# A change to a kernel

A Trainium2 kernel in Tile. Each change is traced through the code before it is run; then its result is given, and at the end why.

## The inputs

From the reference program:

~~~python
kernel_name = 'mk_prb_d2_jaxref_r8_9703f1'
~~~

The reference program's inputs, by name, type and shape:

~~~text
L0_attn_x: float32 [4, 256, 512]
L0_attn_Wq_d: float32 [512, 12]
L0_attn_bq_d: float32 [12]
L0_attn_W_qk: float32 [12, 128]
L0_attn_b_qk: float32 [128]
L0_attn_Wkv_d: float32 [512, 4]
L0_attn_bkv_d: float32 [4]
L0_attn_Wv_u: float32 [4, 512]
L0_attn_bv_u: float32 [512]
L0_attn_Wo: float32 [512, 512]
L0_attn_bo: float32 [512]
L0_ffn_W_gate: float16 [1792, 512]
L0_ffn_W_up: float16 [1792, 512]
L0_ffn_W_down: float16 [512, 1792]
L1_attn_in_proj_w: float32 [512, 2048]
L1_attn_conv_w: float32 [1024, 4]
L1_attn_conv_b: float32 [1024]
L1_attn_x_proj_w: float32 [64, 1024]
L1_attn_dt_proj_w: float32 [1024, 32]
L1_attn_dt_bias: float32 [1024]
L1_attn_A_log: float32 [1024, 16]
L1_attn_D_param: float32 [1024]
L1_attn_out_proj_w: float32 [512, 1024]
L1_attn_dt_ln_w: float32 [32]
L1_attn_B_ln_w: float32 [16]
L1_attn_C_ln_w: float32 [16]
L1_ffn_base_W: float32 [512, 512]
L1_ffn_router_W: float32 [8, 512]
L1_ffn_lora_A: float32 [8, 512, 16]
L1_ffn_lora_B: float32 [8, 16, 512]
~~~

## The kernel

This version passes the check below. Parts that the changes do not touch are left out, as marked.

~~~python
from contextlib import ExitStack
import concourse.bass as bass
import concourse.tile as tile
from concourse import mybir
from concourse._compat import with_exitstack
F16 = mybir.dt.float16
F32 = mybir.dt.float32
F32R = mybir.dt.float32r
AF = mybir.ActivationFunctionType
ALU = mybir.AluOpType
AX = mybir.AxisListType
PSUM = bass.MemoryType.PSUM
DRAM = bass.MemoryType.DRAM
P = 128
B, S, D = 4, 256, 512
T = B * S
NTB = T // P
HC = D // P
NH, KVL, QL = 32, 4, 12
M = 1792
MC = M // P
DIN, NST, KC, RK = 1024, 16, 4, 32
DC = DIN // P
NE, LR = 8, 16
NG = 4
LN_EPS = 1e-5
RMS_EPS = 1e-6
C_ID, C_REP, C_MK, C_MQ, C_REV, C_BLK, C_END = 0, 128, 256, 260, 264, 280, 344
V_CW, V_CB, V_DB, V_AL, V_D, V_END = 0, 4, 5, 6, 22, 23
@with_exitstack
def block_kernel(
    ctx: ExitStack,
# ... lines 33 to 43 left out
    inx_d: bass.AP,
    inz_d: bass.AP,
    vec_d: bass.AP,
    xp_d: bass.AP,
    dtw_d: bass.AP,
    lnw_d: bass.AP,
    ow_d: bass.AP,
    base_d: bass.AP,
    rl_d: bass.AP,
    lb_d: bass.AP,
    out_d: bass.AP,
):
    nc = tc.nc
    mm = nc.tensor.matmul
    keep = ctx.enter_context(tc.tile_pool(name="keep", bufs=1))
    x = keep.tile([P, NTB, D], F32, name="x")
    for tb in range(NTB):
        (nc.sync if tb % 2 == 0 else nc.scalar).dma_start(
            x[:, tb, :], x_d[tb * P : (tb + 1) * P, :]
        )
    cst = keep.tile([P, C_END], F32, name="cst")
    nc.sync.dma_start(cst, cst_d)
    ident = cst[:, C_ID : C_ID + P]
    rep = cst[:, C_REP : C_REP + P]
    eps = keep.tile([P, 2], F32, name="eps")
    nc.vector.memset(eps[:, 0:1], LN_EPS)
    nc.vector.memset(eps[:, 1:2], RMS_EPS)
    def layernorm_T(tbs, pool, psum, dst, bufs, split=None):
        n = len(tbs)
        mv = pool.tile([P, n, 2], F32, tag="ln_mv", name="mv", bufs=2)
        for i, tb in enumerate(tbs):
            st = pool.tile([P, 6], F32, tag="ln_st", name="st", bufs=2)
            nc.vector.bn_stats(st, x[:, tb, :])
            nc.vector.bn_aggr(mv[:, i, :], st)
        rs = pool.tile([P, n], F32, tag="ln_rs", name="rs", bufs=2)
        nc.scalar.activation(rs, mv[:, :, 1], AF.Sqrt, bias=eps[:, 0:1])
        nc.vector.reciprocal(rs, rs)
        for i, tb in enumerate(tbs):
            xn = pool.tile([P, D], F32, tag="ln_xn", name="xn", bufs=bufs)
            nc.vector.tensor_scalar(
                xn, x[:, tb, :], mv[:, i, 0:1], rs[:, i : i + 1], ALU.subtract, ALU.mult
            )
            pt = psum.tile([P, HC, P], F32, tag="mm", name="pt")
            for hc in range(HC):
                nc.tensor.transpose(pt[:, hc, :], xn[:, hc * P : (hc + 1) * P], ident)
            out = dst[:, :, i * P : (i + 1) * P]
            if i % 2 == 0:
                nc.vector.tensor_copy(out, pt)
            else:
                nc.scalar.copy(out, pt)
            if split is not None:
                hi, lo = (t[:, :, i * P : (i + 1) * P] for t in split)
# ... lines 96 to 103 stand in the diff
    ap1 = att.enter_context(tc.tile_pool(name="att", bufs=1, side="right"))
    wlat = ap1.tile([P, HC, QL + P], F32, name="wlat")
    nc.sync.dma_start(wlat, wlat_d)
    wqk = ap1.tile([QL, 1 + 2 * P], F32, name="wqk")
    nc.sync.dma_start(wqk, wqk_d)
    blat = ap1.tile([P, 3], F32, name="blat")
    nc.sync.dma_start(blat, blat_d)
    mat = l0.enter_context(tc.tile_pool(name="mat", bufs=1))
    m_att = mat.tile([P, 2, D], F32, name="m_att")
    with tc.tile_pool(name="fold", bufs=1) as fold:
        wvt = fold.tile([P, 4, P], F32, name="wvt")
        nc.scalar.dma_start(wvt, wvt_d)
        wo = fold.tile([P, 4, D], F32, name="wo")
        nc.scalar.dma_start(wo, wo_d)
        bo = fold.tile([1, D + P], F32, name="bo")
        nc.sync.dma_start(bo, bo_d)
        for hf in range(2):
            pm = psmm.tile([P, D], F32, tag="mm", name="pm")
            for c in range(2):
                mm(pm, lhsT=wvt[:, 2 * hf + c, :], rhs=wo[:, 2 * hf + c, :],
                   start=(c == 0), stop=(c == 1 and hf == 1))
# ... lines 125 to 132 stand in the diff
    nc.gpsimd.memset(zk, 0.0)
    mpl2 = []
    for i in range(2):
        t = ap1.tile([P, 2, 2, 4, 4, 8], F32, name=f"mpl{i}")
        nc.gpsimd.memset(t, 0.0)
        mpl2.append(t)
    def latents(th):
        tok = slice(th * 512, (th + 1) * 512)
        xnT = ap1.tile([P, HC, 512], F32, tag="xnT", name="xnT")
        xs = tuple(
            ffn.tile([P, HC, 512], F32R, tag=f"x{n}", name=f"x{n}") for n in ("hi", "lo")
        )
        layernorm_T(range(4 * th, 4 * th + 4), ap1, psmm, xnT, 2, xs)
        pc = psmm.tile([P, 512], F32, tag="mm", name="pc")
        for hc in range(HC):
            mm(pc[:QL, :], lhsT=wlat[:, hc, 0:QL], rhs=xnT[:, hc, :],
               start=(hc == 0), stop=(hc == HC - 1))
        cq = ap1.tile([QL, 512], F32, tag="cq", name="cq", bufs=2)
        nc.scalar.activation(cq, pc[:QL, :], AF.Identity, bias=wqk[:, 0:1])
        pk = psmm.tile([P, 512], F32, tag="mm", name="pk")
        for hc in range(HC):
            mm(pk, lhsT=wlat[:, hc, QL:], rhs=xnT[:, hc, :],
               start=(hc == 0), stop=(hc == HC - 1))
        nc.scalar.activation(kT[:, tok], pk, AF.Identity, bias=blat[:, 2:3])
        for hf in range(2):
            pq = psmm.tile([P, 512], F32, tag="mm", name="pq")
            mm(pq, lhsT=wqk[:, 1 + hf * P : 1 + (hf + 1) * P], rhs=cq, start=True, stop=True)
            nc.vector.tensor_scalar(
                q8[:, hf, tok], pq, blat[:, hf : hf + 1], 1.0 / KVL**0.5, ALU.add, ALU.mult
            )
        pz = psmm.tile([P, 4, 8], F32, tag="mm", name="pz")
        for i in range(4):
            nc.tensor.transpose(
                pz[:, i, :], kT[0:8, th * 512 + i * P : th * 512 + (i + 1) * P], ident[0:8, 0:8]
            )
        nc.vector.tensor_copy(zk[:, 4 * th : 4 * th + 4, 24:32], pz)
        return xs
    def scores_max(b):
        kbd = ap1.tile([P, 4, S], F32, tag="kbd", name="kbd")
        for h4 in range(4):
            nc.vector.tensor_scalar_mul(
                kbd[:, h4, :], kT[:, b * S : (b + 1) * S], cst[:, C_MK + h4 : C_MK + h4 + 1]
            )
        mpl = mpl2[b % 2]
        for qb in range(2):
            q0 = b * S + qb * P
            for hf in range(2):
                for gp in range(2):
                    for hp in range(2):
                        sc = pssc.tile([P, 2, 512], F32, tag="sc", name="sc")
                        for j in range(2):
                            r0 = 32 * (2 * gp + j)
                            mm(sc[:, j, :], lhsT=q8[r0 : r0 + 32, hf, q0 : q0 + P],
                               rhs=kbd[r0 : r0 + 32, 2 * hp : 2 * hp + 2, :],
                               start=True, stop=True)
                        nc.vector.tensor_reduce(
                            mpl[:, qb, hf, 2 * gp : 2 * gp + 2, 2 * hp : 2 * hp + 2, 4],
                            sc.rearrange("p j (h k) -> p j h k", h=2), AX.X, ALU.max,
                        )
        return mpl
    def attend(b, mpl):
        pm = psmm.tile([P, 2, S], F32, tag="mm", name="pmT")
        for hf in range(2):
            for qb in range(2):
                nc.tensor.transpose(
                    pm[:, hf, qb * P : (qb + 1) * P],
                    mpl[:, qb, hf].rearrange("p g h r -> p (g h r)"), ident,
                )
        qm = ap1.tile([P, 2, S], F32, tag="qm", name="qm", bufs=1)
        nc.vector.tensor_tensor(qm, pm, q8[:, :, b * S : (b + 1) * S], ALU.add)
        qbd = []
        for hf in range(2):
            t = ap1.tile([P, 4, S], F32, tag="qbd", name="qbd", bufs=2)
            for h4 in range(4):
                nc.vector.tensor_scalar_mul(
                    t[:, h4, :], qm[:, hf, :], cst[:, C_MQ + h4 : C_MQ + h4 + 1]
                )
            qbd.append(t)
        av = psav.tile([P, 2, S], F32, tag="av", name="av")
        def weighted(hf, gp, c, hp, pe):
            for j in range(2):
                r0 = 32 * (2 * gp + j)
                for i in range(2):
                    h4 = 2 * hp + i
                    mm(av[r0 : r0 + 32, hf, :],
                       lhsT=zk[:, 2 * b + c, 24 - 8 * h4 : 56 - 8 * h4],
                       rhs=pe[:, j, i * S : (i + 1) * S],
                       start=(c == 0 and h4 == 0), stop=(c == 1 and h4 == 3))
        last = None
        for hf in range(2):
            for gp in range(2):
                for c in range(2):
                    for hp in range(2):
                        sc = pssc.tile([P, 2, 512], F32, tag="sc", name="scT")
                        k0 = b * S + c * P
                        for j in range(2):
                            r0 = 32 * (2 * gp + j)
                            mm(sc[:, j, :], lhsT=kT[r0 : r0 + 32, k0 : k0 + P],
                               rhs=qbd[hf][r0 : r0 + 32, 2 * hp : 2 * hp + 2, :],
                               start=True, stop=True)
                        pe = ap1.tile([P, 2, 512], F32, tag="pe", name="pe", bufs=2)
                        nc.scalar.activation(pe, sc, AF.Exp)
                        if last is not None:
                            weighted(*last)
                        last = (hf, gp, c, hp, pe)
        weighted(*last)
        return av
    def normalize(b, av, o8n):
        o8 = ap1.tile([P, 2, S], F32, tag="o8", name="o8")
        nc.scalar.copy(o8, av)
        pd = psmm.tile([P, 2, S], F32, tag="mm", name="pden")
        mm(pd.rearrange("p a b -> p (a b)"), lhsT=rep, rhs=o8.rearrange("p a b -> p (a b)"),
           start=True, stop=True)
        rd = ap1.tile([P, 2, S], F32, tag="rd", name="rd")
        nc.vector.reciprocal(rd, pd)
        nc.vector.tensor_tensor(o8n[:, :, (b % 2) * S : (b % 2 + 1) * S], o8, rd, ALU.mult)
    def gate_up(th, m, xs, hs):
        wgu = []
        for k in range(2):
            t = ffn.tile([P, HC, P], F32R, tag="wgu", name="wgu", bufs=5)
            nc.gpsimd.dma_start(t, wgu_d[m, :, k])
            wgu.append(t)
        if th == 0 and m % 2 == 1:
            nc.gpsimd.dma_start(wd[:, m - 1 : m + 1, :], wd_d[:, m - 1 : m + 1, :])
        def product(k, name):
            ps = psmm.tile([P, 512], F32, tag="mm", name=name)
            for hc in range(HC):
                for j in range(2):
                    mm(ps, lhsT=wgu[k][:, hc, :], rhs=xs[j][:, hc, :],
                       start=(hc == 0 and j == 0), stop=(hc == HC - 1 and j == 1))
            return ps
        pg = product(0, "pg")
        g = ffn.tile([P, 512], F32, tag="g", name="g", bufs=2)
        nc.scalar.activation(g, pg, AF.Silu)
        pu = product(1, "pu")
# ... lines 268 to 275 stand in the diff
                mm(po, lhsT=o8n[:, hf, i * P : (i + 1) * P], rhs=m_att[:, hf, :],
                   start=(hf == 0), stop=False)
            for m in range(MC):
                for j in range(2):
                    mm(po, lhsT=hs[j][:, m, i * P : (i + 1) * P], rhs=wd[:, m, :],
                       start=False, stop=(m == MC - 1 and j == 1))
# ... lines 282 to 290 stand in the diff
            mpl = scores_max(b)
            for _ in range(2):
                gate_up(th, m, xs, hs)
                m += 1
            av = attend(b, mpl)
            for _ in range(3):
                gate_up(th, m, xs, hs)
                m += 1
            normalize(b, av, o8n)
            for _ in range(2):
# ... lines 301 to 489 stand in the diff
        nc.vector.reciprocal(m2, m2)
        nc.vector.scalar_tensor_tensor(sel, sel, 2.0, over(m2), ALU.mult, ALU.mult)
# ... lines 492 to 554 stand in the diff
        return np.zeros(shape, np.float32)
    def chunked(w, n=P):
        return w.reshape(-1, n, w.shape[1]).transpose(1, 0, 2)
    row = np.arange(P)
    hh, r, h4 = row // 8, row % 8, (row // 8) % 4
    cst = f32((P, C_END))
    cst[:, C_ID : C_ID + P] = np.eye(P)
    cst[:, C_REP : C_REP + P] = (r[:, None] == 4) & (hh[:, None] == hh[None, :])
    mask = h4[:, None] == np.arange(4)[None, :]
    cst[:, C_MK : C_MK + 4] = mask
    cst[:, C_MQ : C_MQ + 4] = np.where(r[:, None] == 4, -1.0, 1.0) * mask
    cst[:, C_REV : C_REV + 2 * NE] = np.tile(np.arange(NE, 0, -1), 2)[None, :]
    for a, z in ((0, RK), (RK, RK + NST), (RK + NST, RK + 2 * NST)):
        cst[a:z, C_BLK + a : C_BLK + z] = 1.0 / (z - a)
    wlat = f32((D, QL + P))
    wlat[:, :QL] = i["L0_attn_Wq_d"]
    wqk = f32((QL, 1 + 2 * P))
    wqk[:, 0] = i["L0_attn_bq_d"]
    blat = f32((P, 3))
    w4 = i["L0_attn_W_qk"].reshape(QL, 2, 16, KVL)
    b4 = i["L0_attn_b_qk"].reshape(2, 16, KVL)
    for k in range(KVL):
        wlat[:, QL + k :: 8] = i["L0_attn_Wkv_d"][:, k : k + 1]
        wqk[:, 1 + k :: 8] = w4[:, :, :, k].reshape(QL, 32)
        blat[k::8, 0:2] = b4[:, :, k].T
        blat[k::8, 2] = i["L0_attn_bkv_d"][k]
    blat[4::8, 2] = 1.0
    blat[5::8, 2] = 1.0
    wvt = f32((NH, 16, 16, 8))
    wv = i["L0_attn_Wv_u"].reshape(KVL, NH, 16)
    for h in range(NH):
        wvt[h, :, h % 16, :KVL] = wv[:, h, :].T
        wvt[h, :, h % 16, KVL] = i["L0_attn_bv_u"][h * 16 : (h + 1) * 16]
    bo = f32((1, D + P))
    bo[0, :D] = i["L0_attn_bo"]
    bo[0, D + 5] = 1.0
    wgu = np.stack([i["L0_ffn_W_gate"], i["L0_ffn_W_up"]])
    wgu = wgu.reshape(2, MC, P, HC, P).transpose(1, 4, 0, 3, 2)
    w_in = i["L1_attn_in_proj_w"].reshape(HC, P, 2, DC, P).transpose(2, 1, 3, 0, 4)
    vec = np.concatenate(
        [i["L1_attn_conv_w"], i["L1_attn_conv_b"][:, None], i["L1_attn_dt_bias"][:, None],
         i["L1_attn_A_log"], i["L1_attn_D_param"][:, None]], axis=1,
    )
    lora_a = i["L1_ffn_lora_A"].transpose(1, 0, 2).reshape(D, NE * LR)
    return {
        "x": i["L0_attn_x"].reshape(T, D),
        "cst": cst,
        "wlat": chunked(wlat),
        "wqk": wqk,
        "blat": blat,
        "wvt": wvt.reshape(4, P, P).transpose(1, 0, 2),
# ... lines 606 to 608 left out
        "wd": chunked(i["L0_ffn_W_down"].T),
        "inx": w_in[0],
        "inz": w_in[1],
        "vec": chunked(vec),
        "xp": chunked(i["L1_attn_x_proj_w"].T),
        "dtw": i["L1_attn_dt_proj_w"].T,
        "lnw": np.concatenate(
            [i["L1_attn_dt_ln_w"], i["L1_attn_B_ln_w"], i["L1_attn_C_ln_w"]]
        )[:, None],
        "ow": chunked(i["L1_attn_out_proj_w"].T),
        "base": chunked(i["L1_ffn_base_W"].T),
        "rl": chunked(np.concatenate([i["L1_ffn_router_W"].T, lora_a], axis=1)),
        "lb": i["L1_ffn_lora_B"].reshape(NE * LR, D),
    }
def kernel(**inputs):
# ... lines 624 to 629 left out
    for name, a in laid.items():
        a = np.ascontiguousarray(a)
        arrays[f"in_{name}"] = a
        args.append(
            nc.dram_tensor(f"in_{name}", a.shape, mybir.dt.from_np(a.dtype), kind="ExternalInput").ap()
        )
    args.append(nc.dram_tensor("out_0", (T, D), F32, kind="ExternalOutput").ap())
# ... lines 637 to 639 left out
    return r.results[0]["out_0"].reshape(B, S, D)
~~~

## The check

Each version is built for the chip and then run in the instruction-level simulator with its race detector on. The run must end, and the outputs must be finite and agree with the reference within bounds. A version can fail by a data race, a semaphore race, a deadlock, NaN or inf, wrong values, a read of memory that it has not written, or a refusal by the build. The simulator fills memory that was never written with NaN and refuses most reads of bytes that still belong to an earlier tile. Tile gives a tile its slot at its first write; tiles of one tag take their slots in the order in which the code first writes them, while other ready work may be reordered; a deadlock over slots is found when the kernel is built. The race detector takes semaphore waits and drains, with what follows from them, as order. Queue order serves between TensorE's matmuls and transposes, except in the row-tile case below; on another engine it does not order a compute instruction's write after an earlier compute instruction's read, whatever the distance. It also counts as data races, when nothing orders them, two engines on one PSUM bank and 32-partition quadrant, reads included; two matmuls from different row tiles of one tiling mode into one bank and quadrant; and two Pool instructions in which different Q7 cores both read or both write the same 16 partitions, the cores being counted from each operand's start partition. A wait on an engine's compute instruction covers its earlier compute instructions. Most reads of SBUF or PSUM bytes last written under another tensor's name are refused, padding included.

## Change 1, to the kernel above

~~~diff
--- before.py
+++ after.py
@@ -96,8 +96,8 @@
                 nc.scalar.copy(hi, pt)
                 nc.vector.tensor_tensor(lo, pt, hi.bitcast(F32), ALU.subtract)
     l0 = ctx.enter_context(ExitStack())
+    psmm = ctx.enter_context(tc.tile_pool(name="psmm", bufs=3, space=PSUM))
     ps0 = ExitStack()
-    psmm = ps0.enter_context(tc.tile_pool(name="psmm", bufs=3, space=PSUM))
     pssc = ps0.enter_context(tc.tile_pool(name="pssc", bufs=2, space=PSUM))
     psav = ps0.enter_context(tc.tile_pool(name="psav", bufs=1, space=PSUM))
     att = ExitStack()
@@ -125,8 +125,9 @@
             if hf == 0:
                 mm(pm, lhsT=bo[:, D : D + P], rhs=bo[:, 0:D], start=False, stop=True)
             nc.vector.tensor_copy(m_att[:, hf, :], pm)
-    ffn = l0.enter_context(tc.tile_pool(name="ffn", bufs=1))
-    wd = ffn.tile([P, MC, D], F32R, name="wd")
+    hid = l0.enter_context(tc.tile_pool(name="hid", bufs=1))
+    wd = hid.tile([P, MC, D], F32R, name="wd")
+    ffn = att.enter_context(tc.tile_pool(name="ffn", bufs=1))
     kT = ap1.tile([P, T], F32, name="kT")
     q8 = ap1.tile([P, 2, T], F32, name="q8")
     zk = ap1.tile([P, NTB, 56], F32, name="zk")
@@ -268,8 +269,8 @@
         nc.vector.tensor_tensor(g, g, pu, ALU.mult)
         nc.gpsimd.tensor_copy(hs[0][:, m, :], g)
         nc.vector.tensor_tensor(hs[1][:, m, :], g, hs[0][:, m, :].bitcast(F32), ALU.subtract)
-    def down(th, hs, o8n):
-        for i in range(4):
+    def down(th, hs, o8n, blocks):
+        for i in blocks:
             tb = 4 * th + i
             po = psmm.tile([P, D], F32, tag="mm", name="po")
             for hf in range(2):
@@ -282,9 +283,9 @@
             nc.vector.tensor_tensor(x[:, tb, :], x[:, tb, :], po, ALU.add)
     for th in range(2):
         xs = latents(th)
-        o8n = ffn.tile([P, 2, 512], F32, tag="o8n", name="o8n")
+        o8n = hid.tile([P, 2, 512], F32, tag="o8n", name="o8n")
         hs = tuple(
-            ffn.tile([P, MC, 512], F32R, tag=f"h{n}", name=f"h{n}") for n in ("hi", "lo")
+            hid.tile([P, MC, 512], F32R, tag=f"h{n}", name=f"h{n}") for n in ("hi", "lo")
         )
         m = 0
         for b in (2 * th, 2 * th + 1):
@@ -301,189 +302,257 @@
                 gate_up(th, m, xs, hs)
                 m += 1
         if th == 0:
-            down(th, hs, o8n)
+            down(th, hs, o8n, range(4))
     att.close()
+    ps0.close()
+    ctx.enter_context(tc.manual_schedule())
     w1 = ctx.enter_context(tc.tile_pool(name="w1", bufs=1, side="right"))
-    inx = w1.tile([P, DC, HC, P], F32, name="inx")
-    nc.sync.dma_start(inx, inx_d)
+    psx = ctx.enter_context(tc.tile_pool(name="psx", bufs=1, space=PSUM))
+    psy = ctx.enter_context(tc.tile_pool(name="psy", bufs=2, space=PSUM))
+    scr = ctx.enter_context(tc.tile_pool(name="scr", bufs=2, space=DRAM))
+    HALF = DC // 2
+    NP = DC // 2
+    NU = NST // NG
+    PER = DC * NU
+    xns, xcs, nrms, bcs, sts, dts, szs, rows = {}, {}, {}, {}, {}, {}, {}, {}
+    live = {}
+    def weights(d, c0):
+        t = w1.tile([P, 2, HC, P], F32, tag="w_in", name="w_in", bufs=3)
+        nc.sync.dma_start(t, d[:, c0 : c0 + 2])
+        return t
+    w_of = {}
+    w_of["x", 0, 0] = weights(inx_d, 0)
     vec = w1.tile([P, DC, V_END], F32, name="vec")
     nc.sync.dma_start(vec, vec_d)
+    w_of["x", 0, 1] = weights(inx_d, 2)
     xpw = w1.tile([P, DC, 64], F32, name="xpw")
     nc.sync.dma_start(xpw, xp_d)
     lnw = w1.tile([64, 1], F32, name="lnw")
     nc.sync.dma_start(lnw, lnw_d)
     dtw = w1.tile([RK, DIN], F32, name="dtw")
     nc.sync.dma_start(dtw, dtw_d)
-    inz = w1.tile([P, DC, HC, P], F32, name="inz")
-    nc.sync.dma_start(inz, inz_d)
-    bw = w1.tile([P, HC, D], F32, name="bw")
-    nc.sync.dma_start(bw, base_d)
-    rl = w1.tile([P, HC, NE + P], F32, name="rl")
-    nc.sync.dma_start(rl, rl_d)
-    lb = w1.tile([P, D], F32, name="lb")
-    nc.sync.dma_start(lb, lb_d)
-    ow = w1.tile([P, DC, D], F32, name="ow")
-    nc.sync.dma_start(ow, ow_d)
+    w_of["x", 0, 2] = weights(inx_d, 4)
     aneg = w1.tile([P, DC, NST], F32, name="aneg")
-    nc.scalar.activation(aneg, vec[:, :, V_AL : V_AL + NST], AF.Exp)
-    nc.vector.tensor_scalar_mul(aneg, aneg, -1.0)
-    down(1, hs, o8n)
-    ps0.close()
-    l0.close()
-    act = ctx.enter_context(tc.tile_pool(name="act", bufs=1))
-    psmm = ctx.enter_context(tc.tile_pool(name="psmm1", bufs=3, space=PSUM))
-    pss = ctx.enter_context(tc.tile_pool(name="pss", bufs=3, space=PSUM))
-    psy = ctx.enter_context(tc.tile_pool(name="psy", bufs=2, space=PSUM))
-    scr = ctx.enter_context(tc.tile_pool(name="scr", bufs=2, space=DRAM))
-    decay = []
-    for i in range(3):
-        t = act.tile([P, NG, S], F32, name=f"decay{i}")
-        nc.gpsimd.memset(t[:, :, 0:1], 0.0)
-        decay.append(t)
-    def normed(b):
-        xn = act.tile([P, HC, S], F32, tag="xn1T", name="xn1T", bufs=2)
-        layernorm_T((2 * b, 2 * b + 1), act, psmm, xn, 1)
-        return xn
-    def conv_pair(xn, xc, c0):
-        px = psmm.tile([P, 2, S], F32, tag="mm", name="px")
-        pad = act.tile([P, 2, KC - 1 + S], F32, tag="pad", name="pad")
-        acc = act.tile([P, 2, S], F32, tag="acc", name="acc")
-        nc.gpsimd.memset(pad[:, :, 0 : KC - 1], 0.0)
+    dgs = w1.tile([P, DC, P], F32, name="dgs")
+    pads = []
+    for i in range(2):
+        t = w1.tile([P, 2, KC - 1 + S], F32, name=f"pad{i}")
+        nc.gpsimd.memset(t[:, :, 0 : KC - 1], 0.0)
+        pads.append(t)
+    def exp_set():
+        nc.scalar.preload_act_table_set("natural_log_exp_and_others")
+    def ln_stats(b):
+        mv = w1.tile([P, 2, 2], F32, tag="mv1", name="mv1", bufs=2)
         for i in range(2):
-            for hc in range(HC):
-                mm(px[:, i, :], lhsT=inx[:, c0 + i, hc, :], rhs=xn[:, hc, :],
-                   start=(hc == 0), stop=(hc == HC - 1))
-        nc.scalar.copy(pad[:, :, KC - 1 :], px)
+            st = w1.tile([P, 6], F32, tag="st1", name="st1", bufs=2)
+            nc.vector.bn_stats(st, x[:, 2 * b + i, :])
+            nc.vector.bn_aggr(mv[:, i, :], st)
+        rs = w1.tile([P, 2], F32, tag="rsn", name="rsn", bufs=2)
+        nc.scalar.activation(rs, mv[:, :, 1], AF.Sqrt, bias=eps[:, 0:1])
+        exp_set()
+        live["ln", b] = mv, rs
+    def ln_scale(b):
+        mv, rs = live["ln", b]
+        nc.vector.reciprocal(rs, rs)
+        out = []
         for i in range(2):
-            v = vec[:, c0 + i, :]
-            nc.scalar.activation(acc[:, i, :], px[:, i, :], AF.Identity, bias=v[:, V_CB : V_CB + 1],
+            t = w1.tile([P, D], F32, tag="xnt", name="xnt", bufs=2)
+            nc.vector.tensor_scalar(
+                t, x[:, 2 * b + i, :], mv[:, i, 0:1], rs[:, i : i + 1], ALU.subtract, ALU.mult
+            )
+            out.append(t)
+        live["xnt", b] = out
+    def ln_turn(b, i):
+        pt = psmm.tile([P, HC, P], F32, tag="mm", name="pt")
+        for hc in range(HC):
+            nc.tensor.transpose(pt[:, hc, :], live["xnt", b][i][:, hc * P : (hc + 1) * P], ident)
+        live["pt", b, i] = pt
+    def ln_copy(b, i):
+        if i == 0:
+            xns[b] = w1.tile([P, HC, S], F32, tag="xn1T", name="xn1T", bufs=2)
+        nc.scalar.copy(xns[b][:, :, i * P : (i + 1) * P], live["pt", b, i])
+    def px_mm(b, p, i):
+        if i == 0:
+            live["px", b, p] = psmm.tile([P, 2, S], F32, tag="mm", name="px")
+        w, px = w_of["x", b, p], live["px", b, p]
+        for hc in range(HC):
+            mm(px[:, i, :], lhsT=w[:, i, hc, :], rhs=xns[b][:, hc, :],
+               start=(hc == 0), stop=(hc == HC - 1))
+    def conv_in(b, p):
+        px = live["px", b, p]
+        nc.scalar.copy(pads[p % 2][:, :, KC - 1 :], px)
+        for i in range(2):
+            v = vec[:, 2 * p + i, :]
+            nc.scalar.activation(px[:, i, :], px[:, i, :], AF.Identity, bias=v[:, V_CB : V_CB + 1],
                                  scale=v[:, V_CW + KC - 1 : V_CW + KC])
-            for k in range(KC - 1):
+    def conv_taps(b, p):
+        if p == 0:
+            xcs[b] = w1.tile([P, DC, S], F32, tag="xc", name="xc", bufs=2)
+        px = live["px", b, p]
+        for k in range(KC - 1):
+            for i in range(2):
                 nc.vector.scalar_tensor_tensor(
-                    acc[:, i, :], pad[:, i, k : k + S], v[:, V_CW + k : V_CW + k + 1],
-                    acc[:, i, :], ALU.mult, ALU.add,
+                    px[:, i, :] if k < KC - 2 else xcs[b][:, 2 * p + i, :],
+                    pads[p % 2][:, i, k : k + S],
+                    vec[:, 2 * p + i, V_CW + k : V_CW + k + 1],
+                    px[:, i, :], ALU.mult, ALU.add,
                 )
-        nc.scalar.activation(xc[:, c0 : c0 + 2, :], acc, AF.Silu)
-    def ssm_params(xc):
-        pp = pss.tile([P, S], F32, tag="s", name="pp")
-        for c in range(DC):
-            mm(pp[:64, :], lhsT=xpw[:, c, :], rhs=xc[:, c, :], start=(c == 0), stop=(c == DC - 1))
-        sp = act.tile([64, S], F32, tag="sp", name="sp")
-        nc.vector.tensor_copy(sp, pp[:64, :])
-        sq = act.tile([64, S], F32, tag="sq", name="sq")
-        nc.scalar.activation(sq, sp, AF.Square)
-        pq = pss.tile([P, S], F32, tag="s", name="pq1")
-        mm(pq[:64, :], lhsT=cst[:64, C_BLK : C_BLK + 64], rhs=sq, start=True, stop=True)
-        rs = act.tile([64, S], F32, tag="sq", name="rs1")
-        nc.scalar.activation(rs, pq[:64, :], AF.Sqrt, bias=eps[:64, 1:2])
+    def conv_silu(b, z=None):
+        nc.scalar.activation(xcs[b], xcs[b], AF.Silu)
+        if z is not None:
+            gate_silu(*z)
+        else:
+            exp_set()
+    def pp_mm(b, h):
+        if h == 0:
+            live["pp"] = psmm.tile([P, 2, S], F32, tag="mm", name="pp")
+        for c in range(h * HALF, (h + 1) * HALF):
+            mm(live["pp"][:64, 0, :], lhsT=xpw[:, c, :], rhs=xcs[b][:, c, :],
+               start=(c == 0), stop=(c == DC - 1))
+    def pp_square(b):
+        pp = live["pp"]
+        sq = w1.tile([64, S], F32, tag="sq", name="sq")
+        nc.scalar.activation(sq, pp[:64, 0, :], AF.Square)
+        mm(pp[:64, 1, :], lhsT=cst[:64, C_BLK : C_BLK + 64], rhs=sq, start=True, stop=True)
+        live["rs"] = w1.tile([64, S], F32, tag="sq", name="rs1")
+        nc.scalar.activation(live["rs"], pp[:64, 1, :], AF.Sqrt, bias=eps[:64, 1:2])
+        exp_set()
+    def pp_norm(b):
+        rs = live["rs"]
         nc.vector.reciprocal(rs, rs)
-        nrm = act.tile([64, S], F32, tag="nrm", name="nrm", bufs=2)
-        nc.vector.scalar_tensor_tensor(nrm, sp, lnw[:, 0:1], rs, ALU.mult, ALU.mult)
-        bc = scr.tile([2 * NST, S], F32, tag="bc", name="bc")
-        nc.sync.dma_start(bc, nrm[RK:, :])
-        rows = []
-        for g in range(NST // NG):
-            pair = []
-            for k in range(2):
-                t = act.tile([P, NG, S], F32, tag=f"bc{g}{k}", name=f"bc{g}{k}")
-                r0 = k * NST + g * NG
-                nc.sync.dma_start(t, bc[r0 : r0 + NG, :].partition_broadcast(P))
-                pair.append(t)
-            rows.append(pair)
-        return nrm, rows
-    def gates(xn, c0):
-        sz = act.tile([P, 2, S], F32, tag="sz", name="sz", bufs=2)
-        pz = psmm.tile([P, 2, S], F32, tag="mm", name="pz1")
+        nrms[b] = w1.tile([64, S], F32, tag="nrm", name="nrm")
+        nc.vector.scalar_tensor_tensor(
+            nrms[b], live["pp"][:64, 0, :], lnw[:, 0:1], rs, ALU.mult, ALU.mult
+        )
+        bcs[b] = scr.tile([2 * NST, S], F32, tag="bc", name="bc")
+        nc.sync.dma_start(bcs[b], nrms[b][RK:, :])
+    def row(b, g, k, pool):
+        t = pool.tile([P, NG, S], F32, tag=f"bc{g}{k}", name=f"bc{g}{k}")
+        r0 = k * NST + g * NG
+        nc.sync.dma_start(t, bcs[b][r0 : r0 + NG, :].partition_broadcast(P))
+        rows[b, g, k] = t
+    def step_in(b, h, q):
+        if q == 0:
+            dts[b, h] = w1.tile([P, HALF, S], F32, tag="dt", name="dt", bufs=2)
+            live["u"] = w1.tile([P, HALF, S], F32, tag="u", name="u")
+        pd = psmm.tile([P, 2, S], F32, tag="mm", name="pdt")
         for i in range(2):
-            for hc in range(HC):
-                mm(pz[:, i, :], lhsT=inz[:, c0 + i, hc, :], rhs=xn[:, hc, :],
-                   start=(hc == 0), stop=(hc == HC - 1))
-        nc.scalar.activation(sz, pz, AF.Silu)
-        return sz
-    def steps(nrm, xc, c0):
-        pd = pss.tile([P, 2, S], F32, tag="s", name="pdt")
-        u = act.tile([P, 2, S], F32, tag="u", name="u")
-        dt = act.tile([P, 2, S], F32, tag="dt", name="dt", bufs=2)
-        dg = act.tile([P, 2, P], F32, tag="dg", name="dg", bufs=2)
+            c = h * HALF + 2 * q + i
+            mm(pd[:, i, :], lhsT=dtw[:, c * P : (c + 1) * P], rhs=nrms[b][0:RK, :],
+               start=True, stop=True)
         for i in range(2):
-            c = c0 + i
-            db = vec[:, c, V_DB : V_DB + 1]
-            mm(pd[:, i, :], lhsT=dtw[:, c * P : (c + 1) * P], rhs=nrm[0:RK, :],
-               start=True, stop=True)
-            nc.scalar.activation(u[:, i, :], pd[:, i, :], AF.Abs, bias=db)
-            nc.scalar.activation(dt[:, i, :], pd[:, i, :], AF.Relu, bias=db)
-            nc.gpsimd.tensor_scalar(
-                dg[:, i, :], ident, vec[:, c, V_D : V_D + 1], 1.0, ALU.mult, ALU.mult
-            )
-        nc.scalar.preload_act_table_set("natural_log_exp_and_others")
+            j = 2 * q + i
+            db = vec[:, h * HALF + j, V_DB : V_DB + 1]
+            nc.scalar.activation(live["u"][:, j, :], pd[:, i, :], AF.Abs, bias=db)
+            nc.scalar.activation(dts[b, h][:, j, :], pd[:, i, :], AF.Relu, bias=db)
+    def step_exp(b, h):
+        u = live["u"]
         nc.scalar.activation(u, u, AF.Exp, scale=-1.0)
-        lw = act.tile([P, 2, S], F32, tag="lw", name="lw")
-        nc.scalar.activation(lw, u, AF.Ln, bias=1.0)
-        e = act.tile([P, 2, S], F32, tag="e", name="e")
-        nc.gpsimd.tensor_scalar(e, u, 1.0, -1.0, ALU.add, ALU.add)
-        nc.gpsimd.tensor_tensor(e, u, e, ALU.subtract)
-        nc.gpsimd.tensor_tensor(e, e, lw, ALU.add)
-        nc.gpsimd.tensor_tensor(dt, dt, e, ALU.add)
-        du = act.tile([P, 2, S], F32, tag="du", name="du", bufs=2)
-        nc.gpsimd.tensor_tensor(du, dt, xc[:, c0 : c0 + 2, :], ALU.mult)
-        return dt, du, dg
-    turn = [0]
-    def scan_chunk(rows, dt, du, dg, xc, sz, c):
-        y = psy.tile([P, S], F32, tag="y", name="y")
-        dt, du, dg = dt[:, c % 2, :], du[:, c % 2, :], dg[:, c % 2, :]
-        mm(y, lhsT=dg, rhs=xc[:, c, :], start=True, stop=False)
-        for g in range(NST // NG):
-            da = decay[turn[0] % len(decay)]
-            turn[0] += 1
-            for n in range(NG):
-                k = g * NG + n
-                nc.scalar.activation(da[:, n, 1:], dt[:, 1:], AF.Exp,
-                                     scale=aneg[:, c, k : k + 1])
-            bx = act.tile([P, NG, S], F32, tag="bx", name="bx", bufs=3)
-            nc.vector.tensor_tensor(
-                bx, rows[g][0], du.unsqueeze(1).to_broadcast([P, NG, S]), ALU.mult
-            )
-            h = act.tile([P, NG, S], F32, tag="h", name="h", bufs=2)
-            nc.vector.tensor_tensor_scan(
-                h.rearrange("p n t -> p (n t)"), da.rearrange("p n t -> p (n t)"),
-                bx.rearrange("p n t -> p (n t)"), 0.0, ALU.mult, ALU.add,
-            )
-            nc.vector.tensor_tensor(bx, h, rows[g][1], ALU.mult)
-            for n in range(NG):
-                mm(y, lhsT=ident, rhs=bx[:, n, :], start=False,
-                   stop=(g == NST // NG - 1 and n == NG - 1))
-        nc.vector.tensor_tensor(xc[:, c, :], y, sz[:, c % 2, :], ALU.mult)
-    def experts(b, xn):
-        ml = act.tile([P, 2, NE + P], F32, tag="ml", name="ml")
-        for i in range(2):
-            pr = pss.tile([P, S], F32, tag="s", name="pr")
-            for hc in range(HC):
-                mm(pr[:, : NE + P], lhsT=xn[:, hc, i * P : (i + 1) * P], rhs=rl[:, hc, :],
-                   start=(hc == 0), stop=(hc == HC - 1))
-            nc.scalar.copy(ml[:, i, :], pr[:, : NE + P])
-        lg = ml[:, :, 0:NE]
-        rev = cst[:, C_REV : C_REV + 2 * NE].rearrange("p (i e) -> p i e", e=NE)
-        m1 = act.tile([P, 2], F32, tag="m1", name="m1")
-        ex = act.tile([P, 2, NE], F32, tag="ex", name="ex")
-        sel = act.tile([P, 2, NE], F32, tag="sel", name="sel")
-        t = act.tile([P, 2, NE], F32, tag="t", name="t")
-        m2 = act.tile([P, 2], F32, tag="m2", name="m2")
-        def over(v):
-            return v.unsqueeze(2).to_broadcast([P, 2, NE])
+        live["lw"] = w1.tile([P, HALF, S], F32, tag="lw", name="lw")
+        nc.scalar.activation(live["lw"], u, AF.Ln, bias=1.0)
+    def step_one(b, h):
+        live["e"] = w1.tile([P, HALF, S], F32, tag="e", name="e")
+        nc.vector.tensor_scalar(live["e"], live["u"], 1.0, -1.0, ALU.add, ALU.add)
+    def step_out(b, h, q, k):
+        s = slice(2 * q, 2 * q + 2)
+        e, dt = live["e"][:, s, :], dts[b, h][:, s, :]
+        if k == 0:
+            nc.gpsimd.tensor_tensor(e, live["u"][:, s, :], e, ALU.subtract)
+        elif k == 1:
+            nc.gpsimd.tensor_tensor(e, e, live["lw"][:, s, :], ALU.add)
+        else:
+            nc.gpsimd.tensor_tensor(dt, dt, e, ALU.add)
+    def step_x(b, p):
+        du = psx.tile([P, 2, S], F32, tag="du", name="du")
+        q = 2 * (p % (NP // 2))
+        nc.vector.tensor_tensor(
+            du, dts[b, p // (NP // 2)][:, q : q + 2, :], xcs[b][:, 2 * p : 2 * p + 2, :], ALU.mult
+        )
+        live["du", b, p] = du
+    def pz_mm(b, p, i):
+        if i == 0:
+            live["pz", b, p] = psmm.tile([P, 2, S], F32, tag="mm", name="pz1")
+        w, pz = w_of["z", b, p], live["pz", b, p]
+        for hc in range(HC):
+            mm(pz[:, i, :], lhsT=w[:, i, hc, :], rhs=xns[b][:, hc, :],
+               start=(hc == 0), stop=(hc == HC - 1))
+    def gate_silu(b, h):
+        for q in range(2):
+            p = h * (NP // 2) + q
+            szs[b, p] = act.tile([P, 2, S], F32, tag="sz", name="sz", bufs=4)
+            nc.scalar.activation(szs[b, p], live["pz", b, p], AF.Silu)
+        exp_set()
+    def decays(u):
+        b, c, g = u // PER, u % PER // NU, u % NU
+        da = decay[u % len(decay)]
+        for n in range(NG):
+            k = g * NG + n
+            nc.scalar.activation(da[:, n, 1:], dts[b, c // HALF][:, c % HALF, 1:], AF.Exp,
+                                 scale=aneg[:, c, k : k + 1])
+    def scan(u):
+        b, c, g = u // PER, u % PER // NU, u % NU
+        da = decay[u % len(decay)]
+        du = live["du", b, c // 2][:, c % 2, :]
+        bx = psx.tile([P, NG, S], F32, tag="bx", name="bx")
+        nc.vector.tensor_tensor(
+            bx, rows[b, g, 0], du.unsqueeze(1).to_broadcast([P, NG, S]), ALU.mult
+        )
+        h = act.tile([P, NG, S], F32, tag="h", name="h", bufs=2)
+        nc.vector.tensor_tensor_scan(
+            h.rearrange("p n t -> p (n t)"), da.rearrange("p n t -> p (n t)"),
+            bx.rearrange("p n t -> p (n t)"), 0.0, ALU.mult, ALU.add,
+        )
+        hc = act.tile([P, NG, S], F32, tag="hc", name="hc", bufs=3)
+        nc.gpsimd.tensor_tensor(hc, h, rows[b, g, 1], ALU.mult)
+        live["hc", u] = hc
+    def states_sum(u):
+        b, c, g = u // PER, u % PER // NU, u % NU
+        if g == 0:
+            live["y", b, c] = psy.tile([P, 2, S], F32, tag="y", name="y")
+        y, hc = live["y", b, c], live.pop(("hc", u))
+        for j in range(2):
+            mm(y, lhsT=ident, rhs=hc[:, 2 * j : 2 * j + 2, :],
+               start=(g == 0 and j == 0), stop=(g == NU - 1 and j == 1))
+        if g == 0:
+            mm(y[:, 0, :], lhsT=dgs[:, c, :], rhs=xcs[b][:, c, :], start=False, stop=False)
+    def gate(b, c):
+        y = live.pop(("y", b, c))
+        nc.vector.tensor_reduce(y[:, 0, :], y.rearrange("p a s -> p s a"), AX.X, ALU.add)
+        nc.vector.tensor_tensor(xcs[b][:, c, :], y[:, 0, :], szs[b, c // 2][:, c % 2, :], ALU.mult)
+    def router(b, i):
+        if i == 0:
+            live["ml"] = act.tile([P, 2, NE + P], F32, tag="ml", name="ml")
+        pr = psmm.tile([P, NE + P], F32, tag="mm", name="pr")
+        for hc in range(HC):
+            mm(pr, lhsT=xns[b][:, hc, i * P : (i + 1) * P], rhs=rl[:, hc, :],
+               start=(hc == 0), stop=(hc == HC - 1))
+        nc.scalar.copy(live["ml"][:, i, :], pr)
+    m1 = w1.tile([P, 2], F32, name="m1")
+    m2 = w1.tile([P, 2], F32, name="m2")
+    b2 = w1.tile([P, 2], F32, name="b2")
+    ex = w1.tile([P, 2, NE], F32, name="ex")
+    sel = w1.tile([P, 2, NE], F32, name="sel")
+    sel2 = w1.tile([P, 2, NE], F32, name="sel2")
+    best = w1.tile([P, 2, NE], F32, name="best")
+    rev = cst[:, C_REV : C_REV + 2 * NE].rearrange("p (i e) -> p i e", e=NE)
+    def over(v):
+        return v.unsqueeze(2).to_broadcast([P, 2, NE])
+    def first_of(out, val, top):
+        nc.vector.tensor_reduce(top, val, AX.X, ALU.max)
+        nc.vector.tensor_tensor(out, val, over(top), ALU.is_equal)
+        nc.vector.tensor_tensor(out, out, rev, ALU.mult)
+        nc.vector.tensor_reduce(m1, out, AX.X, ALU.max)
+        nc.vector.tensor_tensor(out, out, over(m1), ALU.is_equal)
+    def route_exp(b):
+        lg = live["ml"][:, :, 0:NE]
         nc.vector.tensor_reduce(m1, lg, AX.X, ALU.max)
         nc.vector.tensor_tensor(ex, lg, over(m1), ALU.subtract)
         nc.scalar.activation(ex, ex, AF.Exp)
-        def first_of(out, val, best):
-            nc.vector.tensor_reduce(best, val, AX.X, ALU.max)
-            nc.vector.tensor_tensor(out, val, over(best), ALU.is_equal)
-            nc.vector.tensor_tensor(out, out, rev, ALU.mult)
-            nc.vector.tensor_reduce(m1, out, AX.X, ALU.max)
-            nc.vector.tensor_tensor(out, out, over(m1), ALU.is_equal)
+    def route_pick(b):
         first_of(sel, ex, m2)
-        nc.vector.scalar_tensor_tensor(t, sel, -4.0, ex, ALU.mult, ALU.add)
-        sel2 = act.tile([P, 2, NE], F32, tag="sel2", name="sel2")
-        b2 = act.tile([P, 2], F32, tag="b2", name="b2")
-        first_of(sel2, t, b2)
+        nc.vector.scalar_tensor_tensor(best, sel, -4.0, ex, ALU.mult, ALU.add)
+        first_of(sel2, best, b2)
+    def route_weigh(b):
         nc.vector.tensor_tensor(sel, sel, sel2, ALU.add)
         nc.vector.tensor_tensor(sel, sel, ex, ALU.mult)
         nc.vector.tensor_tensor(m2, m2, b2, ALU.add)
@@ -492,63 +561,200 @@
         mid = act.tile([P, 2, NE, LR], F32, tag="mid", name="mid")
         for i in range(2):
             nc.vector.tensor_tensor(
-                mid[:, i], ml[:, i, NE:].rearrange("p (e r) -> p e r", r=LR),
+                mid[:, i], live["ml"][:, i, NE:].rearrange("p (e r) -> p e r", r=LR),
                 sel[:, i, :].unsqueeze(2).to_broadcast([P, NE, LR]), ALU.mult,
             )
-        pt = pss.tile([P, S], F32, tag="s", name="pt1")
+        live["mid"] = mid
+    def expert_turn(b):
+        pt = psmm.tile([P, S], F32, tag="mm", name="pt1")
         for i in range(2):
             nc.tensor.transpose(
-                pt[:, i * P : (i + 1) * P], mid[:, i].rearrange("p e r -> p (e r)"), ident
+                pt[:, i * P : (i + 1) * P], live["mid"][:, i].rearrange("p e r -> p (e r)"), ident
             )
-        mt = act.tile([P, S], F32, tag="mt", name="mt")
-        nc.scalar.copy(mt, pt)
+        live["mt"] = act.tile([P, S], F32, tag="mt", name="mt")
+        nc.scalar.copy(live["mt"], pt)
+    def dense(b, i, k):
+        if k == 0:
+            live["po", i] = psmm.tile([P, D], F32, tag="mm", name="po1")
+        po = live["po", i]
+        for hc in (2 * k, 2 * k + 1):
+            mm(po, lhsT=xns[b][:, hc, i * P : (i + 1) * P], rhs=bw[:, hc, :],
+               start=(hc == 0), stop=False)
+    def expert_out(b, i):
+        mm(live["po", i], lhsT=live["mt"][:, i * P : (i + 1) * P], rhs=lb, start=False, stop=True)
+    def add_x(b, i):
+        tb = 2 * b + i
+        nc.vector.tensor_tensor(x[:, tb, :], x[:, tb, :], live["po", i], ALU.add)
+    def out_mm(b, i, c):
+        if c == 0:
+            live["yo", i] = psmm.tile([P, D], F32, tag="mm", name="po2")
+        mm(live["yo", i], lhsT=xcs[b][:, c, i * P : (i + 1) * P], rhs=ow[:, c, :],
+           start=(c == 0), stop=(c == DC - 1))
+    def out_x(b, i):
+        tb = 2 * b + i
+        nc.vector.tensor_tensor(x[:, tb, :], x[:, tb, :], live["yo", i], ALU.add)
+        nc.sync.dma_start(out_d[tb * P : (tb + 1) * P, :], x[:, tb, :])
+    def load_x(b, p):
+        w_of["x", b, p] = weights(inx_d, 2 * p)
+    def load_z(b, p):
+        w_of["z", b, p] = weights(inz_d, 2 * p)
+    ln_stats(0)
+    down(1, hs, o8n, [0])
+    ln_scale(0)
+    nc.scalar.activation(aneg, vec[:, :, V_AL : V_AL + NST], AF.Exp)
+    for i in range(2):
+        ln_turn(0, i)
+        ln_copy(0, i)
+    nc.vector.tensor_scalar_mul(aneg, aneg, -1.0)
+    for c in range(DC):
+        nc.gpsimd.tensor_scalar(
+            dgs[:, c, :], ident, vec[:, c, V_D : V_D + 1], 1.0, ALU.mult, ALU.mult
+        )
+    for p in range(NP):
         for i in range(2):
-            tb = 2 * b + i
-            po = psmm.tile([P, D], F32, tag="mm", name="po1")
-            mm(po, lhsT=mt[:, i * P : (i + 1) * P], rhs=lb, start=True, stop=False)
-            for hc in range(HC):
-                mm(po, lhsT=xn[:, hc, i * P : (i + 1) * P], rhs=bw[:, hc, :],
-                   start=False, stop=(hc == HC - 1))
-            nc.vector.tensor_tensor(x[:, tb, :], x[:, tb, :], po, ALU.add)
-    def finish(b, yg):
+            px_mm(0, p, i)
+        conv_in(0, p)
+        conv_taps(0, p)
+        if p == 0:
+            load_x(0, 3)
+        elif p < 3:
+            load_z(0, p - 1)
+    conv_silu(0)
+    down(1, hs, o8n, [1])
+    pp_mm(0, 0)
+    pp_mm(0, 1)
+    pp_square(0)
+    pp_norm(0)
+    down(1, hs, o8n, [2])
+    for q in range(2):
+        step_in(0, 0, q)
+    step_exp(0, 0)
+    step_one(0, 0)
+    for q in range(2):
+        for k in range(3):
+            step_out(0, 0, q, k)
+    row(0, 0, 0, w1)
+    row(0, 0, 1, w1)
+    down(1, hs, o8n, [3])
+    l0.close()
+    act = ctx.enter_context(tc.tile_pool(name="act", bufs=1))
+    decay = []
+    for i in range(3):
+        t = act.tile([P, NG, S], F32, name=f"decay{i}")
+        nc.gpsimd.memset(t[:, :, 0:1], 0.0)
+        decay.append(t)
+    for g in range(1, NU):
+        for k in range(2):
+            row(0, g, k, act)
+    bw = act.tile([P, HC, D], F32, name="bw")
+    rl = act.tile([P, HC, NE + P], F32, name="rl")
+    lb = act.tile([P, D], F32, name="lb")
+    ow = act.tile([P, DC, D], F32, name="ow")
+    for p in range(2):
         for i in range(2):
-            tb = 2 * b + i
-            po = psmm.tile([P, D], F32, tag="mm", name="po2")
-            for c in range(DC):
-                mm(po, lhsT=yg[:, c, i * P : (i + 1) * P], rhs=ow[:, c, :],
-                   start=(c == 0), stop=(c == DC - 1))
-            nc.vector.tensor_tensor(x[:, tb, :], x[:, tb, :], po, ALU.add)
-            nc.sync.dma_start(out_d[tb * P : (tb + 1) * P, :], x[:, tb, :])
-    def new_xc():
-        return act.tile([P, DC, S], F32, tag="xc", name="xc", bufs=2)
-    xn, xc = normed(0), new_xc()
-    for c in range(0, DC, 2):
-        conv_pair(xn, xc, c)
-    nrm, rows = ssm_params(xc)
-    ready = steps(nrm, xc, 0)
+            pz_mm(0, p, i)
+    nc.sync.dma_start(rl, rl_d)
+    nc.sync.dma_start(bw, base_d)
+    nc.sync.dma_start(lb, lb_d)
+    nc.sync.dma_start(ow, ow_d)
+    gate_silu(0, 0)
+    step_x(0, 0)
+    at = {}
+    def put(b, s, f, *a):
+        at.setdefault(b * PER + s, []).append((f, a))
     for b in range(B):
-        more = b + 1 < B
-        if more:
-            xn_next, xc_next = normed(b + 1), new_xc()
-        for c in range(0, DC, 2):
-            sz = gates(xn, c)
-            now = ready
-            if c + 2 < DC:
-                ready = steps(nrm, xc, c + 2)
-            if more and c < DC // 2:
-                conv_pair(xn_next, xc_next, 2 * c)
-                conv_pair(xn_next, xc_next, 2 * c + 2)
-            if c == DC // 2:
-                experts(b, xn)
-                if more:
-                    nrm_next, rows_next = ssm_params(xc_next)
-            if more and c + 2 == DC:
-                ready = steps(nrm_next, xc_next, 0)
+        nxt = b + 1
+        if b:
             for i in range(2):
-                scan_chunk(rows, *now, xc, sz, c + i)
-        finish(b, xc)
-        if more:
-            xn, xc, nrm, rows = xn_next, xc_next, nrm_next, rows_next
+                for c in range(DC):
+                    put(b, 4 * i + c // 2, out_mm, b - 1, i, c)
+                put(b, 4 * i + 5, out_x, b - 1, i)
+        put(b, 1, step_in, b, 1, 0)
+        put(b, 2, step_in, b, 1, 1)
+        put(b, 3, step_exp, b, 1)
+        put(b, 4, step_one, b, 1)
+        for q in range(2):
+            for k in range(3):
+                put(b, 5 + 3 * q + k, step_out, b, 1, q, k)
+        put(b, 10, load_z, b, 2)
+        put(b, 12, load_z, b, 3)
+        for p in (2, 3):
+            for i in range(2):
+                put(b, 9 + 2 * p + i, pz_mm, b, p, i)
+        if nxt == B:
+            put(b, 17, gate_silu, b, 1)
+        else:
+            put(b, 1, ln_stats, nxt)
+            put(b, 2, ln_scale, nxt)
+            put(b, 3, ln_turn, nxt, 0)
+            put(b, 4, ln_copy, nxt, 0)
+            put(b, 4, ln_turn, nxt, 1)
+            put(b, 5, ln_copy, nxt, 1)
+            for p in range(NP):
+                put(b, 2 + 2 * p, load_x, nxt, p)
+                for i in range(2):
+                    put(b, 6 + 2 * p + i, px_mm, nxt, p, i)
+                put(b, 8 + 2 * p, conv_in, nxt, p)
+                put(b, 9 + 2 * p, conv_taps, nxt, p)
+            put(b, 17, conv_silu, nxt, (b, 1))
+            put(b, 18, pp_mm, nxt, 0)
+            put(b, 19, pp_mm, nxt, 1)
+            put(b, 20, pp_square, nxt)
+            put(b, 21, pp_norm, nxt)
+            put(b, 22, step_in, nxt, 0, 0)
+            put(b, 23, step_in, nxt, 0, 1)
+            put(b, 23, step_exp, nxt, 0)
+            put(b, 24, step_one, nxt, 0)
+            for q in range(2):
+                for k in range(3):
+                    put(b, 24 + 3 * q + k, step_out, nxt, 0, q, k)
+            put(b, 26, load_z, nxt, 0)
+            put(b, 28, load_z, nxt, 1)
+            for p in range(2):
+                for i in range(2):
+                    put(b, 28 + 2 * p + i, pz_mm, nxt, p, i)
+            put(nxt, 0, gate_silu, nxt, 0)
+            for g in range(NU):
+                put(b, PER - NU + 1 + g, row, nxt, g, 0, w1 if g == 0 else act)
+                put(b, PER - NU + 1 + g, row, nxt, g, 1, w1 if g == 0 else act)
+        put(b, 19, router, b, 0)
+        put(b, 20, router, b, 1)
+        put(b, 21, route_exp, b)
+        put(b, 22, route_pick, b)
+        put(b, 23, route_weigh, b)
+        put(b, 24, expert_turn, b)
+        put(b, 24, dense, b, 0, 0)
+        put(b, 25, dense, b, 0, 1)
+        put(b, 26, dense, b, 1, 0)
+        put(b, 27, dense, b, 1, 1)
+        put(b, 27, expert_out, b, 0)
+        put(b, 27, expert_out, b, 1)
+        put(b, 28, add_x, b, 0)
+        put(b, 28, add_x, b, 1)
+    total = B * PER
+    decays(0)
+    decays(1)
+    for u in range(total + 2):
+        if u + 2 < total:
+            decays(u + 2)
+        for f, a in at.get(u, ()):
+            f(*a)
+        if u < total:
+            scan(u)
+        if u % (2 * NU) == 2 * NU - 1 and u + 1 < total:
+            step_x((u + 1) // PER, (u + 1) % PER // (2 * NU))
+        last = u - 2
+        if last >= 0 and last % NU == NU - 1:
+            c = last % PER // NU
+            gate(last // PER, c)
+            if last // PER == B - 1 and c < DC - 1:
+                for i in range(2):
+                    out_mm(B - 1, i, c)
+        if 1 <= u <= total:
+            states_sum(u - 1)
+    for i in range(2):
+        out_mm(B - 1, i, DC - 1)
+        out_x(B - 1, i)
 def _layout(i):
     import numpy as np
     def f32(shape):
~~~

### Trace

1. The diff, hunk by hunk.
   - Pools: `psmm` (3 banks) moves from `ps0` to `ctx`, so it lives to the end.
   - `wd`, `o8n`, `hhi` and `hlo` move to the new pool `hid`. `ffn` now closes with `att`.
   - `down` takes a list of blocks.
   - The second layer is rewritten. The new PSUM pool is `psx` (bufs 1: `du`, `bx`), beside `psy` (bufs 2), with `manual_schedule()` entered before them. Work is queued by step in `at`, with handles in the dict `live`.
   - `router`, `expert_turn`, `dense` and `out_mm` all take `psmm` tag `mm`. `out_mm` keeps its tile under `live["yo", i]`.

2. PSUM size. `psmm` has 3 tiles of 2 KiB, 3 banks. In `psx`, `du` is 2·256·4 = 2 KiB (1 bank) and `bx` is 4 KiB (2 banks). `psy` has 2 banks. The sum is 8 of 8. Before `ps0.close()` it is 3 + 4 + 1 = 8. Both fit.

3. SBUF, roughly in KiB. While `l0` is open: keep about 18, mat 4, hid 28 + 4 + 56 = 88, w1 about 87; near 197. After `l0.close()`: keep 18, w1 87, act about 95; near 200. The Trainium skill gives about 208 usable, so both fit with more than 5 to spare.

4. Operand legality. Is GpSimd given PSUM? `nc.gpsimd.tensor_tensor(hc, h, rows[b, g, 1], ALU.mult)` has three SBUF operands, and `step_out` uses `e`, `u`, `lw`, `dt`, all in `w1`. Are two VectorE inputs in PSUM? `bx` reads rows (SBUF) and `du` (PSUM); the scan reads `da` (SBUF) and `bx` (PSUM); the taps read `pads` (SBUF) and `px` (PSUM); `pp_norm` reads `pp` and `rs` (SBUF). One PSUM tensor input each, fp32 writes. Closed.

5. Accumulation groups. In `states_sum`, g=0, j=0 starts all 512 columns of `y`, the `dgs` matmul adds into half 0, and g=3, j=1 stops. In `pp`, half 1 starts after half 0 is complete; per the Trainium skill's PSUM page `first_mm` clears bits, not data, so half 0 stays readable. Sound.

6. Unit pipeline, PER = 32, NU = 4. For c=0: `states_sum(3)` runs in iteration 4 and `gate` in iteration 5, ahead of `states_sum(4)`, which opens the next `y`. Rows for g are last read at step 28+g and rewritten at 29+g. `decays(0)` of the next batch is issued at step 30, and the last `step_out` for its `dt` at 24+5 = 29. `dt` (bufs 2), `nrm`, `u` and `xc` are each retired before reuse: for example `xcs[nxt]` opens at step 9 and the last `out_mm` on `xcs[b-1]` is at step 7. Closed.

7. `w_in`, 3 slots: next-batch x loads at steps 2, 4, 6, 8, used at 6–7, 8–9, 10–11, 12–13. z2 loads at 10 after x1's use at 9, and z3 at 12 after x2's use at 11. z0 and z1 load at 26 and 28. No shortage.

8. `psmm`, middle batch b=1, live tiles by step.
   - Step 0: `gate_silu` was queued in the earlier batch, so it frees both `pz1` tiles before `yo0` opens.
   - Step 4: `yo0`, `pt0`, then `yo1` gives 3; `ln_copy` frees `pt0`, then `ln_turn` opens the second `pt`: 3.
   - Step 8: `yo1`, `px` 0, `px` 1: 3.
   - Step 13: `px` 2, `px` 3, `pz` 2: 3, then `conv_taps` frees one. Step 15: the same pattern.
   - Step 28: `po0`, `po1`, next `pz` 0: 3, then `add_x`.
   
   It never exceeds 3, with no spare.

9. Last batch, b=3. The added condition is `if last // PER == B - 1 and c < DC - 1:` followed by `out_mm(B - 1, i, c)` for i in 0, 1. Gate c=0 happens at last=99, u=101, step 5. There `c == 0` opens a new `live["yo", 0]` and a new `live["yo", 1]`. They are read only by `out_x(B-1, i)` after the loop, and their last matmul is c=7, also after the loop. So two of the three `mm` slots are held from step 5 to the end.

10. Does that meet the earlier batch's output too? For b=3, `put(b, 4 * i + c // 2, out_mm, b - 1, i, c)` with i=1 runs at steps 4 to 7, and `out_x(2, 1)` at step 9. Step 4 opens tile A under `live["yo", 1]` and adds c=0, 1; step 5 adds c=2, 3. Then step 9's replacement tile takes the key at the end of iteration 5. Steps 6 and 7 therefore add batch 2's c=4..7 into batch 3's tile, and `out_x(2, 1)` adds that tile to block 5. Those sums are wrong whatever the schedule.

11. Slots for the rest of b=3: one left once A's last matmul is done. `pz` 2 opens at 13 and `pz` 3 at 15, with `put(b, 17, gate_silu, b, 1)` reading both. In strict program order that already needs four. With only per-engine order kept, is it fatal? ScalarE reads `pz` 2 in the first `Silu`, separately from `pz` 3. To arrive there it needs `decays(19)`, which needs unit 16's scan; `hc` for that unit needs `states_sum(13)`, issued on TensorE in iteration 14, before the stalled `pz` 3. ScalarE can reach it, so this place alone does not prove a cycle if engines advance separately.

12. Next, the experts of b=3. `dense(3, 0, 0)` opens `po0` at step 24 after `expert_turn`'s tile is read; it takes the only free slot. `dense(3, 1, 0)` at step 26 must first-write `po1`. `po0` is released only by `add_x(3, 0)` at step 28, which needs `expert_out(3, 0)`, at step 27 on TensorE, behind the `po1` matmul. The other two slots wait for `out_mm(3, i, 7)`, later still on TensorE. TensorE waits for itself: a cycle in written order even when every other engine runs ahead freely.

13. Could reordering break it? `expert_out` for i=0 ahead of `po1`'s first write would do so. The kernel enters `tc.manual_schedule()` just before this section, which by its name keeps the written order; the unseen behaviour of that call is the only escape, and it leads to step 10's wrong values.

14. Weighing. Pools, operands and early batches hold. The first fault is the `mm` slot cycle of batch 3, met while the kernel is built; step 10's mixing of two batches under one key would come only after a successful build. The forecast is a deadlock over slots, with wrong values as the fallback.

Verdict before the run: it deadlocks (chance of passing: 3 in 100).

### Result

The version deadlocked.

~~~text
DeadlockException: Deadlock detected!
Tile po1_5272 (needed by I-5273, InstMatmult from kernel.py::581) is waiting for a slot of tag 'mm' of pool 'psmm' (bufs=3); all of that tag's slots are held by po1_5237, po2_4901, po2_4903.
If the tiles on a line above must be live at the same time, raise bufs= for their tag or give some of them another tag.
  line 843, in kernel: with tile.TileContext(nc) as tc:
~~~

## Trying a fix

Steps 9 and 12 found this fault. In the message, `po2_4901` and `po2_4903` are the tiles held early, `po1_5237` is the first `dense` tile, and `po1_5272` waits. A repair must open the `yo` tiles after `add_x`, which also cures step 10's reused key.

~~~diff
--- before.py
+++ after.py
@@ -748,7 +748,8 @@
             c = last % PER // NU
             gate(last // PER, c)
-            if last // PER == B - 1 and c < DC - 1:
+            if last // PER == B - 1 and c == DC - 2:
                 for i in range(2):
-                    out_mm(B - 1, i, c)
+                    for k in range(DC - 1):
+                        out_mm(B - 1, i, k)
         if 1 <= u <= total:
             states_sum(u - 1)
~~~

Gate c=6 of batch 3 falls at last=123, u=125, step 29. Both `add_x` calls ran at step 28 and `out_x(2, 1)` at step 9, so two of three slots suffice and no key is reused. Chunks 0 to 6 still precede the loop's end, and c=7 closes each sum. Earlier batches were scheduled without a stall. The remaining risk is a race or a wrong value that the deadlock hid. Chance of passing: 84 in 100.

The patched version stopped with an error in the simulator.

~~~text
RuntimeError: an output partially overlaps an input of the same instruction, and the engine reads and writes as it goes rather than reading the whole input first, so it would read bytes it has already written. Use disjoint tensors, an exact alias, or a layout whose writes trail its reads.
~~~

### A second try, on top of the first

The first fault is gone: the version now builds, and the simulator meets one that the deadlock hid. The message is about one instruction's output and input and prints no name. In the printed lines only `gate` fits: `tensor_reduce` reads all 2·256 columns of `y` through `p a s -> p s a` and writes `y[:, 0, :]`, 256 of them. That is a part of its input, neither disjoint nor an exact alias. The change's split of `y` into halves brought it in. The taps on `px`, the in-place `Silu` and the `step_out` operations alias exactly. A repair needs a disjoint output. `xcs[b][:, c, :]` serves without a new tile: its last readers for chunk c, `step_x` and the `dgs` matmul, precede the gate, and the following product may rewrite it as an exact alias.

~~~diff
--- before.py
+++ after.py
@@ -518,6 +518,7 @@
     def gate(b, c):
         y = live.pop(("y", b, c))
-        nc.vector.tensor_reduce(y[:, 0, :], y.rearrange("p a s -> p s a"), AX.X, ALU.add)
-        nc.vector.tensor_tensor(xcs[b][:, c, :], y[:, 0, :], szs[b, c // 2][:, c % 2, :], ALU.mult)
+        out = xcs[b][:, c, :]
+        nc.vector.tensor_reduce(out, y.rearrange("p a s -> p s a"), AX.X, ALU.add)
+        nc.vector.tensor_tensor(out, out, szs[b, c // 2][:, c % 2, :], ALU.mult)
     def router(b, i):
         if i == 0:
~~~

The reduction now reads PSUM and writes SBUF, so nothing overlaps, and the product's output equals its first input exactly. No tile, slot or byte of SBUF is added. The `dgs` matmul has read chunk c before `y` is complete, and `out_mm` still reads only the gated product. What remains is a race or a wrong value later in the run, such as in the folded PSUM use of `pp`. Chance of passing: 83 in 100.

The patched version passed the check.

The run confirms that the deadlock and the overlap are gone; the patched version was not run on a chip. It cures both faults for the check. Chunks 0 to 5 lose their early `out_mm`, and the sum goes to SBUF. Three wordings fail. "must open the `yo` tiles after `add_x`": for the slots, `expert_out` and `add_x` for i=0 ahead of `po1`'s first write would do too. "no key is reused": `live["yo", 0]` and `live["yo", 1]` both are, but only after `out_x(2, 0)` at step 5 and `out_x(2, 1)` at step 9. "A repair needs a disjoint output": summing all states into one `[P, S]` tile, as before the change, would need no reduction at all.

## Why change 1 failed

Under `tc.manual_schedule()`, a tile that waits for a slot of its tag stalls the engine that would write it first, and the build stops when every holder's release lies behind that engine's stalled instruction. The slots and their holders come from `bufs=3` and the message, the order from the code as traced in step 12. Before the change `finish(b, xc)` opened each `po2`, ran all its matmuls and read it before the next one, after `experts` was done.

The second rule is the simulator's, for an instruction like this `tensor_reduce`, which reads and writes as it goes: an output may be disjoint from an input or an exact alias of it, and a partial overlap is refused unless its writes are seen to trail its reads. Before the change `y` was one `[P, S]` tile that no instruction wrote in place: the sum was complete in PSUM and `scan_chunk` multiplied it straight into `xc`. In the order `p s a` each column of `gate` is written after both of its reads, so it is not shown that the engine would have computed a wrong sum; the simulator refused the form.

On a chip. The build stops while the instructions are being ordered, so no program exists and nothing reaches a chip.

The trace in hindsight. The forecast of a deadlock was right, and step 12 decided it.

Step 9 is false in "They are read only by `out_x(B-1, i)` after the loop": `out_x(2, 1)` at step 9 of batch 3 also reads `live["yo", 1]`, as step 10 goes on to show.

Step 10's key mixing stands in the printed code but was not run. The patched version does not have it, since its `out_mm(B - 1, ...)` starts at step 29, past `out_x` at 9.

Step 11's doubt is consistent with the message, which stops at `po1` and not at `pz1`. Step 13 rests on a guess about `manual_schedule()`; the result shows that no reordering escaped the cycle.

Step 4 counted PSUM inputs but did not compare outputs with inputs, and it left out `gate`. So the "operands" that step 14 says hold did not: the simulator refused one once the build succeeded, a fault besides step 14's fallback of wrong values.

To carry over. When a change starts accumulations early and finishes them after a loop, count the pool tag's slots they hold for every other tile of that tag in between, and check that the shared dict key is not still in use by the previous batch. For each instruction whose output overlaps a part of its own input, ask for a disjoint output, an exact alias, or a layout whose writes the simulator sees to trail its reads.
